# A change to a kernel

A Trainium2 kernel in Tile for eight cores. Each change is traced through the code before it is run; then its result is given, and at the end why.

## The reference

~~~python
import numpy as np
import jax
import jax.numpy as jnp
def _softmax(x, axis=-1):
    return jax.nn.softmax(x, axis=axis)
def _gelu(x):
    return jax.nn.gelu(x, approximate=True)
def _silu(x):
    return jax.nn.silu(x)
def _sigmoid(x):
    return jax.nn.sigmoid(x)
def _layernorm(x, axis=-1, eps=1e-05):
    m = jnp.mean(x, axis=axis, keepdims=True)
    v = jnp.var(x, axis=axis, keepdims=True)
    return (x - m) / jnp.sqrt(v + eps)
def _scatter_add(tgt, idx, src, axis=0):
    return tgt.at[idx].add(src)
def _segment_sum(src, seg, n):
    return jax.ops.segment_sum(src, seg, n)
kernel_name = 'mk_recurrent_d1_jaxref_r4_6749d9'
def setup_float32(seed: int=0):
    np.random.seed(seed)
    _w = jnp.asarray
    def _L0_attn_setup():
        import jax, jax.numpy as jnp
        import numpy as np
        D_MODEL = 512
        N_HEADS = 16
        HEAD_DIM = D_MODEL // N_HEADS
        SCALE = HEAD_DIM ** (-0.5)
        key = jax.random.key(0)
        ks = jax.random.split(key, 9)
        B, L, D = (4, 1024, D_MODEL)
        s = 1.0 / np.sqrt(D)
        inp = {'x': jax.random.normal(ks[0], (B, L, D), dtype=jnp.float32)}
        inp['Wq'] = jax.random.normal(ks[1], (D, D), dtype=jnp.float32) * s
        inp['bq'] = jnp.zeros((D,), dtype=jnp.float32)
        inp['Wk'] = jax.random.normal(ks[2], (D, D), dtype=jnp.float32) * s
        inp['bk'] = jnp.zeros((D,), dtype=jnp.float32)
        inp['Wv'] = jax.random.normal(ks[3], (D, D), dtype=jnp.float32) * s
        inp['bv'] = jnp.zeros((D,), dtype=jnp.float32)
        inp['Wo'] = jax.random.normal(ks[4], (D, D), dtype=jnp.float32) * s
        inp['bo'] = jnp.zeros((D,), dtype=jnp.float32)
        return inp
    _L0_attn_in = _L0_attn_setup()
    def _L0_ffn_setup():
        import jax, jax.numpy as jnp
        import numpy as np
        HIDDEN = 512
        INTER = 2048
        SCALE = 64.0
        def fwht(x):
            orig_shape = x.shape
            n = orig_shape[-1]
            x = x.reshape(-1, n)
            h = 1
            while h < n:
                x = x.reshape(-1, n // (2 * h), 2, h)
                a, b = (x[:, :, 0, :], x[:, :, 1, :])
                x = jnp.stack([a + b, a - b], axis=2).reshape(-1, n)
                h *= 2
            return (x / jnp.sqrt(jnp.asarray(n, x.dtype))).reshape(orig_shape)
        key = jax.random.key(0)
        ks = jax.random.split(key, 8)
        inp = jax.random.normal(ks[0], (4, 512, HIDDEN), dtype=jnp.float32)
        SU_ug = jnp.where(jax.random.bernoulli(ks[1], 0.5, (HIDDEN,)), 1.0, -1.0).astype(jnp.float32)
        SU_dp = jnp.where(jax.random.bernoulli(ks[2], 0.5, (INTER,)), 1.0, -1.0).astype(jnp.float32)
        Wscale_ug = jax.random.uniform(ks[3], (2 * INTER,), jnp.float32, 0.5, 1.5)
        Wscale_dp = jax.random.uniform(ks[4], (HIDDEN,), jnp.float32, 0.5, 1.5)
        W_up = jax.random.normal(ks[5], (INTER, HIDDEN), dtype=jnp.float32) * 0.02
        W_gate = jax.random.normal(ks[6], (INTER, HIDDEN), dtype=jnp.float32) * 0.02
        W_down = jax.random.normal(ks[7], (HIDDEN, INTER), dtype=jnp.float32) * 0.02
        return {'input': inp, 'SU_ug': SU_ug, 'SU_dp': SU_dp, 'Wscale_ug': Wscale_ug, 'Wscale_dp': Wscale_dp, 'W_up': W_up, 'W_gate': W_gate, 'W_down': W_down}
    _L0_ffn_in = _L0_ffn_setup()
    _d = {'L0_attn_x': _L0_attn_in['x'], 'L0_attn_Wq': _L0_attn_in['Wq'], 'L0_attn_bq': _L0_attn_in['bq'], 'L0_attn_Wk': _L0_attn_in['Wk'], 'L0_attn_bk': _L0_attn_in['bk'], 'L0_attn_Wv': _L0_attn_in['Wv'], 'L0_attn_bv': _L0_attn_in['bv'], 'L0_attn_Wo': _L0_attn_in['Wo'], 'L0_attn_bo': _L0_attn_in['bo'], 'L0_ffn_SU_ug': _L0_ffn_in['SU_ug'], 'L0_ffn_SU_dp': _L0_ffn_in['SU_dp'], 'L0_ffn_Wscale_ug': _L0_ffn_in['Wscale_ug'], 'L0_ffn_Wscale_dp': _L0_ffn_in['Wscale_dp'], 'L0_ffn_W_up': _L0_ffn_in['W_up'], 'L0_ffn_W_gate': _L0_ffn_in['W_gate'], 'L0_ffn_W_down': _L0_ffn_in['W_down']}
    _x0 = _d['L0_attn_x']
    _d['L0_attn_x'] = jax.random.normal(jax.random.fold_in(jax.random.key(0), 1), (8, 512, 512), dtype=_x0.dtype)
    del _x0
    return _d
def reference_float32(L0_attn_x, L0_attn_Wq, L0_attn_bq, L0_attn_Wk, L0_attn_bk, L0_attn_Wv, L0_attn_bv, L0_attn_Wo, L0_attn_bo, L0_ffn_SU_ug, L0_ffn_SU_dp, L0_ffn_Wscale_ug, L0_ffn_Wscale_dp, L0_ffn_W_up, L0_ffn_W_gate, L0_ffn_W_down):
    def _L0_attn_ref(x, Wq, bq, Wk, bk, Wv, bv, Wo, bo):
        import jax, jax.numpy as jnp
        import numpy as np
        D_MODEL = 512
        N_HEADS = 16
        HEAD_DIM = D_MODEL // N_HEADS
        SCALE = HEAD_DIM ** (-0.5)
        B, L, D = x.shape
        H, Hd = (N_HEADS, HEAD_DIM)
        q = jnp.einsum('bld,ed->ble', x, Wq) + bq
        k = jnp.einsum('bld,ed->ble', x, Wk) + bk
        v = jnp.einsum('bld,ed->ble', x, Wv) + bv
        phi_q = jax.nn.elu(q) + 1.0
        phi_k = jax.nn.elu(k) + 1.0
        phi_q = phi_q.reshape(B, L, H, Hd)
        phi_k = phi_k.reshape(B, L, H, Hd)
        v = v.reshape(B, L, H, Hd)
        kv_sum = jnp.cumsum(phi_k * v, axis=1)
        context = (phi_q * kv_sum).reshape(B, L, D) * SCALE
        return jnp.einsum('bld,ed->ble', context, Wo) + bo
    def _L0_ffn_ref(input, SU_ug, SU_dp, Wscale_ug, Wscale_dp, W_up, W_gate, W_down):
        import jax, jax.numpy as jnp
        import numpy as np
        HIDDEN = 512
        INTER = 2048
        SCALE = 64.0
        def fwht(x):
            orig_shape = x.shape
            n = orig_shape[-1]
            x = x.reshape(-1, n)
            h = 1
            while h < n:
                x = x.reshape(-1, n // (2 * h), 2, h)
                a, b = (x[:, :, 0, :], x[:, :, 1, :])
                x = jnp.stack([a + b, a - b], axis=2).reshape(-1, n)
                h *= 2
            return (x / jnp.sqrt(jnp.asarray(n, x.dtype))).reshape(orig_shape)
        n = SU_ug.shape[0]
        x = input.reshape(-1, n)
        x = fwht(x * SU_ug) / SCALE
        x_up = x @ W_up.T * (Wscale_ug[:INTER] * SCALE)
        x_gate = x @ W_gate.T * (Wscale_ug[INTER:] * SCALE)
        x = jax.nn.silu(x_gate) * x_up
        x = fwht(x * SU_dp) / SCALE
        x = x @ W_down.T * (Wscale_dp * SCALE)
        return x.reshape(input.shape)
    x = L0_attn_x
    xn = _layernorm(x, axis=-1)
    s = _L0_attn_ref(xn, L0_attn_Wq, L0_attn_bq, L0_attn_Wk, L0_attn_bk, L0_attn_Wv, L0_attn_bv, L0_attn_Wo, L0_attn_bo)
    g = _silu(_L0_ffn_ref(xn, L0_ffn_SU_ug, L0_ffn_SU_dp, L0_ffn_Wscale_ug, L0_ffn_Wscale_dp, L0_ffn_W_up, L0_ffn_W_gate, L0_ffn_W_down))
    x = x + s * g
    return x
_drawn_inputs = setup_float32
def setup_float32(seed=0):
    import zlib
    import numpy as np
    out = dict(_drawn_inputs(seed))
    spreads = {'L0_attn_bq': (0.0, 0.305),
     'L0_attn_bk': (0.0, 0.281),
     'L0_attn_bv': (0.0, 0.1),
     'L0_attn_bo': (0.0, 0.8)}
    factors = {}
    for name, (base, spread) in spreads.items():
        noise = np.random.default_rng([zlib.crc32(name.encode()), seed]).standard_normal(out[name].shape)
        drawn = base * np.exp(spread * noise) if base else spread * noise
        out[name] = jnp.asarray(drawn.astype(out[name].dtype))
    for name, factor in factors.items():
        out[name] = (out[name] * factor).astype(out[name].dtype)
    return out
def setup_inputs():
    return {k: jnp.asarray(v).astype(jnp.bfloat16) for k, v in setup_float32(0).items()}
def reference(**inputs):
    out = reference_float32(**{k: v.astype(jnp.float32) for k, v in inputs.items()})
    return jax.tree.map(lambda v: v.astype(jnp.bfloat16), out)
~~~

## The kernel

This version passes the check below.

~~~python
import numpy as np
import concourse.bass as bass
from concourse import mybir
from concourse.libnrt import ArmIdentity, get_dma_mask_from_physical
BF = mybir.dt.bfloat16
F32 = mybir.dt.float32
ACT = mybir.ActivationFunctionType
ALU = mybir.AluOpType
RANKS = ("core_a", "core_b", "hbm")
GROUPS = [list(range(8))]
def input_shard_spec():
    return {
        "L0_attn_x": (RANKS, None, None),
        "L0_ffn_W_up": (RANKS, None),
        "L0_ffn_W_gate": (RANKS, None),
        "L0_ffn_W_down": (RANKS, None),
        "L0_ffn_Wscale_dp": (RANKS,),
        "L0_attn_Wo": (RANKS, None),
        "L0_attn_Wq": (("core_b", "hbm"), None),
        "L0_attn_Wv": (("core_b", "hbm"), None),
    }
def _hadamard(n):
    h = np.ones((1, 1), dtype=np.float32)
    while h.shape[0] < n:
        h = np.block([[h, h], [h, -h]])
    return h
def _phys_of_rank(arm, rank):
    base = arm.logical - arm.logical % 8
    for k in range(128):
        a = ArmIdentity(k, n=128)
        if a.logical == base + rank:
            return a
    raise AssertionError("rank not found")
def kernel(tc, ins, outs):
    nc = tc.nc
    out = outs[0]
    x = ins["L0_attn_x"]
    Wq, Wk, Wv, Wo = (ins["L0_attn_W" + c] for c in "qkvo")
    bq, bk, bv, bo = (ins["L0_attn_b" + c] for c in "qkvo")
    Wup, Wgate, Wdown = ins["L0_ffn_W_up"], ins["L0_ffn_W_gate"], ins["L0_ffn_W_down"]
    SU_ug, SU_dp = ins["L0_ffn_SU_ug"], ins["L0_ffn_SU_dp"]
    Ws_ug, Ws_dp = ins["L0_ffn_Wscale_ug"], ins["L0_ffn_Wscale_dp"]
    import ml_dtypes
    consts = np.concatenate([np.eye(128, dtype=np.float32), _hadamard(128)], axis=1)
    const_dram = nc.inline_tensor(consts.astype(ml_dtypes.bfloat16), name="ident_h128")
    from contextlib import ExitStack
    ET = mybir.EngineType
    with ExitStack() as ctx:
        ctx.enter_context(tc.manual_schedule(engines={ET.PE, ET.DVE, ET.Activation, ET.Pool}))
        sb = ctx.enter_context(tc.tile_pool(name="sb", bufs=1))
        big = ctx.enter_context(tc.tile_pool(name="big", bufs=1))
        wk2 = ctx.enter_context(tc.tile_pool(name="wk2", bufs=3))
        ps = ctx.enter_context(tc.tile_pool(name="ps", bufs=5, space=bass.MemoryType.PSUM))
        ptr = ctx.enter_context(tc.tile_pool(name="ptr", bufs=3, space=bass.MemoryType.PSUM))
        def psum(shape, dt=F32):
            return ps.tile(shape, dt, name="pst", tag="pst")
        def psum_t(shape, dt=BF):
            return ptr.tile(shape, dt, name="ptt", tag="ptt")
        cst = sb.tile([128, 256], BF, name="cst")
        x_sb = sb.tile([128, 4, 512], BF, name="x_sb")
        late = ctx.enter_context(tc.tile_pool(name="late", bufs=1))
        ug_nat = late.tile([128, 5, 512], BF, name="ug_nat", tag="late")
        wk_nat = sb.tile([128, 4, 512], BF, name="wk_nat")
        qv_nat = sb.tile([128, 2, 512], BF, name="qv_nat")
        qv_send = sb.tile([128, 2, 4, 128], BF, name="qv_send")
        wqT = sb.tile([128, 4, 4, 128], BF, name="wqT")
        wvT = sb.tile([128, 4, 4, 128], BF, name="wvT")
        vecA = sb.tile([16, 128], BF, name="vecA")
        vecB = sb.tile([48, 128], BF, name="vecB")
        wsdp = sb.tile([64, 1], BF, name="wsdp")
        bo_bc = sb.tile([128, 512], BF, name="bo_bc")
        ident = cst[:, 0:128]
        had = cst[:, 128:256]
        def vrow(v):
            return v.rearrange("(r p) -> r p", p=128)
        def wrows(w):
            return w.rearrange("(j p) i -> p j i", p=128)
        def x_load(eng, t):
            eng.dma_start(x_sb[:, t, :], x[0, t * 128:(t + 1) * 128, :])
        x_load(nc.sync, 0)
        x_load(nc.scalar, 1)
        x_load(nc.sync, 2)
        nc.scalar.dma_start(cst[:], const_dram[:, :])
        x_load(nc.sync, 3)
        nc.sync.dma_start(wk_nat[:, 0:2, :], wrows(Wk[0:256, :]))
        nc.sync.dma_start(wk_nat[:, 2:4, :], wrows(Wk[256:512, :]))
        nc.sync.dma_start(qv_nat[:, 0, :], Wq[:, :])
        nc.sync.dma_start(qv_nat[:, 1, :], Wv[:, :])
        nc.sync.dma_start(vecA[0:4, :], vrow(bk))
        nc.sync.dma_start(vecA[4:8, :], vrow(bv))
        nc.sync.dma_start(vecA[8:12, :], vrow(bq))
        nc.sync.dma_start(vecA[12:16, :], vrow(SU_ug))
        for h in range(2):
            nc.sync.dma_start(ug_nat[:, 2 * h, :], Wup[h * 128:(h + 1) * 128, :])
            nc.sync.dma_start(ug_nat[:, 2 * h + 1, :], Wgate[h * 128:(h + 1) * 128, :])
        nc.sync.dma_start(vecB[0:32, :], vrow(Ws_ug))
        nc.sync.dma_start(vecB[32:48, :], vrow(SU_dp))
        nc.sync.dma_start(wsdp[:, 0:1], Ws_dp.rearrange("(p o) -> p o", o=1))
        ones = sb.tile([128, 512], F32, name="ones")
        nc.gpsimd.memset(ones[:], 1.0)
        xs = sb.tile([128, 4, 512], BF, name="xs")
        zt = xs[:, 0, :]
        nc.vector.memset(zt, 0.0)
        pw = psum([128, 512])
        for _ in range(9):
            nc.tensor.matmul(pw[:], lhsT=xs[:, 0, 0:128], rhs=zt, start=True, stop=True)
        wug = big.tile([128, 8, 4, 256], BF, name="wug", offset=0)
        wst = big.tile([128, 8, 7, 2, 128], BF, name="wst", offset=16384)
        ug_send = sb.tile([128, 4, 256], BF, name="ug_send")
        st_send = sb.tile([128, 8, 2, 128], BF, name="st_send")
        wd_all = sb.tile([128, 8, 16, 64], BF, name="wd_all")
        wd_send = sb.tile([128, 16, 64], BF, name="wd_send")
        wo_all = sb.tile([128, 8, 4, 64], BF, name="wo_all")
        wo_send = sb.tile([128, 4, 64], BF, name="wo_send")
        head_cm = tc.collective(replica_groups=GROUPS, shared_outs=[wqT[:], wvT[:], wug[:], wst[:]], sems=4)
        head = head_cm.__enter__()
        def quad_send():
            for arm in tc.SwitchCoreId([mybir.EngineType.Pool], n=128):
                rank = arm.logical % 8
                peers = [_phys_of_rank(arm, rank - rank % 4 + k) for k in range(4)]
                for m, dst in enumerate((wqT, wvT)):
                    transfers = []
                    for k, peer in enumerate(peers):
                        assert get_dma_mask_from_physical(int(arm), int(peer)) == 0xFFFF
                        transfers.append(bass.RemoteDMATransfer(
                            dma_engine_mask=0xF << (4 * k), src=qv_send[:, m],
                            dst=bass.Dst(dst[:, rank % 4], rid=peer.pa.rid, pnc=peer.pa.pnc, write_sem=head.sems[m].sem)))
                    head.remote_dma_fused(transfers)
        def ug_broadcast():
            return head.remote_dma_broadcast_einops(wug[:], ug_send[:], remote_sem=head.sems[2], repeat="R p i f -> S p R i f")
        def st_broadcast():
            return head.remote_dma_broadcast_einops(wst[:], st_send[:, 1:8], remote_sem=head.sems[3], repeat="R p m i f -> S p R m i f")
        mv = sb.tile([128, 4, 2], F32, name="mv")
        neg_half = sb.tile([128, 4], F32, name="neg_half")
        nc.gpsimd.memset(neg_half[:], -0.5)
        var = sb.tile([128, 4], F32, name="var")
        std = sb.tile([128, 2], F32, name="std")
        eps = sb.tile([128, 1], F32, name="eps")
        nc.vector.memset(eps[:], 1e-5)
        rstd = sb.tile([128, 4], F32, name="rstd")
        xn = sb.tile([128, 4, 512], BF, name="xn")
        xnT = sb.tile([128, 4, 512], BF, name="xnT")
        st = sb.tile([128, 4, 6], F32, name="st")
        def stats(t):
            nc.vector.bn_stats(st[:, t, :], x_sb[:, t, :])
        def aggr(t):
            nc.vector.bn_aggr(mv[:, t, :], st[:, t, :])
        def rsqrt_var(t0, t1):
            nc.gpsimd.tensor_scalar_add(var[:, t0:t1], mv[:, t0:t1, 1], 1e-5)
            nc.gpsimd.tensor_tensor(rstd[:, t0:t1], var[:, t0:t1], neg_half[:, t0:t1], ALU.pow)
        def xn_vector(t):
            nc.vector.tensor_scalar(xn[:, t, :], x_sb[:, t, :], mv[:, t, 0:1], rstd[:, t:t + 1], ALU.subtract, ALU.mult)
        def xn_scalar(t):
            nc.scalar.activation(xn[:, t, :], x_sb[:, t, :], ACT.Identity, bias=nmr[:, t:t + 1], scale=rstd[:, t:t + 1])
        stats(0)
        stats(1)
        aggr(0)
        aggr(1)
        nc.scalar.activation(std[:], mv[:, 0:2, 1], ACT.Sqrt, bias=eps[:])
        nc.scalar.preload_act_table(ACT.Exp)
        stats(2)
        nc.vector.reciprocal(rstd[:, 0:2], std[:])
        xn_vector(0)
        xn_vector(1)
        def evac(eng, dst, src):
            (nc.vector.tensor_copy if eng == "v" else nc.scalar.copy)(dst, src)
        def x_T(t, alloc):
            p = alloc([128, 4, 128], BF)
            for d in range(4):
                nc.tensor.transpose(p[:, d, :], xn[:, t, d * 128:(d + 1) * 128], ident)
            return p
        def w_T(nat_t, jh):
            p = psum_t([128, 4, 256])
            for j in range(2):
                for i in range(4):
                    nc.tensor.transpose(p[:, i, j * 128:(j + 1) * 128], nat_t[:, jh * 2 + j, i * 128:(i + 1) * 128], ident)
            return p
        def cols(wT, jh):
            return wT[:, :, jh * 256:(jh + 1) * 256]
        wkT = sb.tile([128, 4, 512], BF, name="wkT")
        def proj_half(p, wT, o, h):
            for i in range(4):
                nc.tensor.matmul(p[:, h * 256:(h + 1) * 256], lhsT=wT[:, i, o * 128:(o + 1) * 128],
                                 rhs=xnT[:, i, h * 256:(h + 1) * 256], start=(i == 0), stop=(i == 3))
        stats(3)
        pk0 = w_T(wk_nat, 0)
        evac("a", cols(wkT, 0), pk0[:])
        px0 = x_T(0, psum_t)
        evac("v", xnT[:, :, 0:128], px0[:])
        px1 = x_T(1, psum)
        evac("v", xnT[:, :, 128:256], px1[:])
        aggr(2)
        aggr(3)
        rsqrt_var(2, 4)
        pk1 = w_T(wk_nat, 1)
        evac("a", cols(wkT, 1), pk1[:])
        pqv = psum_t([128, 2, 4, 128])
        for m in range(2):
            for i in range(4):
                nc.tensor.transpose(pqv[:, m, i, :], qv_nat[:, m, i * 128:(i + 1) * 128], ident)
        evac("v", qv_send[:], pqv[:])
        pv = psum_t([128, 16])
        nc.tensor.transpose(pv[:], vecA[:], ident[0:16, 0:16])
        vtA = sb.tile([128, 16], F32, name="vtA")
        bp1 = sb.tile([128, 12], F32, name="bp1")
        nb = sb.tile([128, 12], F32, name="nb")
        nc.vector.tensor_copy(vtA[:], pv[:])
        nc.vector.tensor_scalar_mul(nb[:], vtA[:, 0:12], -1.0)
        quad_send()
        k0 = psum([128, 512])
        proj_half(k0, wkT, 0, 0)
        k1 = psum([128, 512])
        proj_half(k1, wkT, 1, 0)
        xn_vector(2)
        xn_vector(3)
        pu0 = w_T(ug_nat, 0)
        evac("a", ug_send[:], pu0[:])
        ug_inc = ug_broadcast()
        px2 = x_T(2, psum_t)
        evac("v", xnT[:, :, 256:384], px2[:])
        px3 = x_T(3, psum_t)
        evac("v", xnT[:, :, 384:512], px3[:])
        k2 = psum([128, 512])
        proj_half(k2, wkT, 2, 0)
        k3 = psum([128, 512])
        proj_half(k3, wkT, 3, 0)
        nc.vector.tensor_scalar_add(bp1[:], vtA[:, 0:12], 1.0)
        for d in range(4):
            nc.vector.tensor_scalar(xs[:, d, :], xnT[:, d, :], vtA[:, 12 + d:13 + d], float(512.0 ** -0.5), ALU.mult, ALU.mult)
        pu1 = w_T(ug_nat, 1)
        evac("v", st_send[:, 0:4].rearrange("p (g c) i f -> p g (c i) f", g=2),
             pu1[:].rearrange("p i (g f) -> p g i f", g=2))
        late_nat = late.tile([128, 5, 512], BF, name="late_nat", tag="late")
        wd_nat = late_nat[0:64, 0:4, :].rearrange("p a b -> p (a b)")
        wo_nat = late_nat[0:64, 4, :]
        nc.sync.dma_start(wd_nat, Wdown[:, :])
        nc.sync.dma_start(wo_nat, Wo[:, :])
        nc.sync.dma_start(bo_bc[:], bo.rearrange("(o f) -> o f", o=1).broadcast_to([128, 512]))
        xb = sb.tile([128, 4, 512], BF, name="xb")
        xhT = sb.tile([128, 4, 512], BF, name="xhT")
        def x_block(k):
            if k < 2:
                nc.vector.tensor_tensor(xb[:, 2 * k:2 * k + 2, :], xs[:, 0:2, :], xs[:, 2:4, :], (ALU.add, ALU.subtract)[k])
            else:
                nc.vector.tensor_tensor(xs[:, k - 2:4:2, :], xb[:, 0:4:2, :], xb[:, 1:4:2, :], (ALU.add, ALU.subtract)[k - 2])
        def x_had(d):
            p = psum_t([128, 512], F32)
            nc.tensor.matmul(p[:], lhsT=had, rhs=xs[:, d, :], start=True, stop=True)
            return p
        phik = sb.tile([128, 4, 512], BF, name="phik")
        phiq = sb.tile([128, 4, 512], F32, name="phiq")
        ctxT = sb.tile([128, 4, 512], BF, name="ctxT")
        cum = sb.tile([128, 4, 512], F32, name="cum")
        def proj(wT, o):
            p = psum([128, 512])
            for i in range(4):
                nc.tensor.matmul(p[:], lhsT=wT[:, o, i, :], rhs=xnT[:, i, :], start=(i == 0), stop=(i == 3))
            return p
        def phi_relu(p, c):
            m = wk2.tile([128, 512], F32, name="m", tag="a")
            nc.scalar.activation(m[:], p[:], ACT.Relu, bias=nb[:, c:c + 1], scale=-1.0)
            return m
        def phi_exp(m):
            e = wk2.tile([128, 512], F32, name="e", tag="b")
            nc.scalar.activation(e[:], m[:], ACT.Exp, scale=-1.0)
            return e
        def phi_half(p, m, e, c, h):
            cc = slice(h * 256, (h + 1) * 256)
            nc.scalar.activation(m[:, cc], p[:, cc], ACT.Relu, bias=nb[:, c:c + 1], scale=-1.0)
            nc.scalar.activation(e[:, cc], m[:, cc], ACT.Exp, scale=-1.0)
        def phi_max(dst, p, e, c):
            nc.vector.scalar_tensor_tensor(dst, p[:], bp1[:, c:c + 1], e[:], ALU.add, ALU.max)
        def v_sum(p, o):
            kv = wk2.tile([128, 512], F32, name="kv", tag="d")
            nc.vector.scalar_tensor_tensor(kv[:], p[:], vtA[:, 4 + o:5 + o], phik[:, o, :], ALU.add, ALU.mult)
            nc.vector.tensor_tensor_scan(cum[:, o, :], ones[:], kv[:], 0.0, ALU.mult, ALU.add)
        def q_ctx(o):
            nc.gpsimd.tensor_tensor(ctxT[:, o, :], phiq[:, o, :], cum[:, o, :], ALU.mult)
        wds = sb.tile([64, 2048], BF, name="wds")
        quad_inc = 16
        head.wait_inc(head.sems[0], quad_inc, acquire=[wqT[:]])
        head.wait_inc(head.sems[1], quad_inc, acquire=[wvT[:]])
        xf = sb.tile([128, 2, 2, 256], F32, name="xf")
        sf = xf[:, :, :, 0:128]
        nc.gpsimd.tensor_tensor(sf[:, 0], st_send[:, 0], st_send[:, 1], ALU.add)
        nc.gpsimd.tensor_tensor(st_send[:, 4], st_send[:, 0], st_send[:, 1], ALU.add)
        nc.gpsimd.tensor_tensor(sf[:, 1], sf[:, 0], st_send[:, 2], ALU.subtract)
        nc.gpsimd.tensor_tensor(st_send[:, 5], sf[:, 0], st_send[:, 2], ALU.subtract)
        nc.gpsimd.tensor_tensor(st_send[:, 6], st_send[:, 2], st_send[:, 0], ALU.subtract)
        nc.gpsimd.tensor_tensor(st_send[:, 7], st_send[:, 3], sf[:, 1], ALU.subtract)
        st_inc = st_broadcast()
        nc.gpsimd.tensor_scalar_mul(wds[:], wd_nat, wsdp[:, 0:1])
        head.wait_inc(head.sems[2], ug_inc, acquire=[wug[:]])
        x_block(0)
        mk0 = wk2.tile([128, 512], F32, name="m", tag="a")
        ek0 = wk2.tile([128, 512], F32, name="e", tag="b")
        mk1 = wk2.tile([128, 512], F32, name="m", tag="a")
        ek1 = wk2.tile([128, 512], F32, name="e", tag="b")
        phi_half(k0, mk0, ek0, 0, 0)
        phi_half(k1, mk1, ek1, 1, 0)
        proj_half(k0, wkT, 0, 1)
        vtB = sb.tile([128, 48], F32, name="vtB")
        phi_half(k0, mk0, ek0, 0, 1)
        proj_half(k1, wkT, 1, 1)
        phi_half(k1, mk1, ek1, 1, 1)
        phi_max(phik[:, 0, :], k0, ek0, 0)
        proj_half(k2, wkT, 2, 1)
        mk2 = phi_relu(k2, 2)
        phi_max(phik[:, 1, :], k1, ek1, 1)
        x_block(1)
        proj_half(k3, wkT, 3, 1)
        mk3 = phi_relu(k3, 3)
        ek2 = phi_exp(mk2)
        ek3 = phi_exp(mk3)
        phi_max(phik[:, 2, :], k2, ek2, 2)
        q0 = proj(wqT, 0)
        mq0 = phi_relu(q0, 8)
        q1 = proj(wqT, 1)
        phi_max(phik[:, 3, :], k3, ek3, 3)
        x_block(2)
        mq1 = phi_relu(q1, 9)
        eq0 = phi_exp(mq0)
        eq1 = phi_exp(mq1)
        phi_max(phiq[:, 0, :], q0, eq0, 8)
        x_block(3)
        q2 = proj(wqT, 2)
        mq2 = phi_relu(q2, 10)
        phi_max(phiq[:, 1, :], q1, eq1, 9)
        q3 = proj(wqT, 3)
        mq3 = phi_relu(q3, 11)
        eq2 = phi_exp(mq2)
        eq3 = phi_exp(mq3)
        pv = psum_t([128, 48])
        nc.tensor.transpose(pv[:], vecB[:], ident[0:48, 0:48])
        evac("a", vtB[:], pv[:])
        v0 = proj(wvT, 0)
        phi_max(phiq[:, 2, :], q2, eq2, 10)
        v_sum(v0, 0)
        v1 = proj(wvT, 1)
        phi_max(phiq[:, 3, :], q3, eq3, 11)
        v_sum(v1, 1)
        v2 = proj(wvT, 2)
        v_sum(v2, 2)
        for d in range(4):
            p = x_had(d)
            evac("a", xhT[:, d, :], p[:])
        nc.scalar.preload_act_table(ACT.Silu)
        v3 = proj(wvT, 3)
        v_sum(v3, 3)
        xt = xn[:].rearrange("p m (i f) -> p m i f", i=2)
        b11, b12 = xhT[:, 0:2, 0:256], xhT[:, 0:2, 256:512]
        b21, b22 = xhT[:, 2:4, 0:256], xhT[:, 2:4, 256:512]
        nc.gpsimd.tensor_tensor(xt[:, 0], b12, b11, ALU.subtract)
        nc.gpsimd.tensor_tensor(xf[:, 0], b22, b12, ALU.subtract)
        nc.gpsimd.tensor_tensor(xf[:, 1], xf[:, 0], b11, ALU.add)
        nc.gpsimd.tensor_tensor(xt[:, 3], b21, xf[:, 1], ALU.subtract)
        q_ctx(0)
        q_ctx(1)
        sudp = sb.tile([128, 16], F32, name="sudp")
        nc.vector.tensor_scalar_mul(sudp[:], vtB[:, 32:48], float(1.0 / np.sqrt(2048.0)))
        hT = sb.tile([128, 16, 512], BF, name="hT")
        def gate_mm(r):
            pg = psum([128, 512])
            for i in range(4):
                nc.tensor.matmul(pg[:], lhsT=wug[:, r, i, 128:256], rhs=xhT[:, i, :], start=(i == 0), stop=(i == 3))
            return pg
        def up_mm(r):
            pu = psum([128, 512])
            for i in range(4):
                nc.tensor.matmul(pu[:], lhsT=wug[:, r, i, 0:128], rhs=xhT[:, i, :], start=(i == 0), stop=(i == 3))
            return pu
        def gate_silu(pg, blk):
            sg = wk2.tile([128, 512], F32, name="sg", tag="a")
            nc.scalar.activation(sg[:], pg[:], ACT.Silu, scale=vtB[:, 16 + blk:17 + blk])
            return sg
        def up_mul(pu, sg, blk):
            nc.vector.scalar_tensor_tensor(hT[:, blk, :], pu[:], vtB[:, blk:blk + 1], sg[:], ALU.mult, ALU.mult)
        def ug_block(r):
            pg = gate_mm(r)
            pu = up_mm(r)
            up_mul(pu, gate_silu(pg, 2 * r), 2 * r)
        A22, A11, A12, S1, S2, S3, S4 = range(7)
        def product(dst, m, r, rhs):
            for i in range(2):
                nc.tensor.matmul(dst, lhsT=wst[:, r, m, i, :], rhs=rhs[:, i, :], start=(i == 0), stop=(i == 1))
        def pair_bank(r, m0, rhs0, m1, rhs1):
            p = psum_t([128, 2, 256], F32)
            product(p[:, 0], m0, r, rhs0)
            product(p[:, 1], m1, r, rhs1)
            return p
        def st_a(r):
            if r % 4 < 2:
                pv = wk2.tile([128, 4, 256], F32, name="pv", tag="pv", bufs=2)
            else:
                pv = cum[:, 2 * (r % 2):2 * (r % 2) + 2, :].rearrange("p a (b f) -> p (a b) f", b=2)
            uv = wk2.tile([128, 2, 256], F32, name="uv", tag="b")
            s5 = wk2.tile([128, 1, 256], F32, name="s5", tag="d")
            x16 = pair_bank(r, A11, b11, S2, xt[:, 1])
            nc.scalar.copy(pv[:, 0], x16[:, 0])
            nc.vector.tensor_tensor(uv[:, 0], x16[:, 1], pv[:, 0], ALU.add)
            x57 = pair_bank(r, S1, xt[:, 0], S3, xt[:, 2])
            nc.scalar.copy(s5[:, 0], x57[:, 0])
            nc.vector.tensor_tensor(uv[:, 1], x57[:, 1], uv[:, 0], ALU.add)
            nc.gpsimd.tensor_tensor(pv[:, 1:4:2], uv[:], s5[:].broadcast_to([128, 2, 256]), ALU.add)
            return r, pv, uv
        def st_b(state):
            r, pv, uv = state
            x23 = pair_bank(r, A12, b21, S4, b22)
            x4 = psum([128, 256])
            product(x4[:], A22, r, xt[:, 3])
            nc.vector.tensor_tensor(pv[:, 0:2], x23[:], pv[:, 0:2], ALU.add)
            sg = gate_silu(pv[:, 0:2].rearrange("p a f -> p (a f)"), 2 * r + 1)
            nc.vector.tensor_tensor(pv[:, 2], x4[:], uv[:, 1], ALU.add)
            return r, pv, sg
        def st_mul(state):
            r, pv, sg = state
            up_mul(pv[:, 2:4].rearrange("p a f -> p (a f)"), sg, 2 * r + 1)
        def down_shard_a():
            po = psum_t([128, 4, 64])
            for b in range(4):
                nc.tensor.transpose(po[:, b, :], wo_nat[:, b * 128:(b + 1) * 128], ident[0:64, 0:64])
            nc.scalar.mul(wo_send[:], po[:], float(32 ** -0.5))
            pd = psum_t([128, 16, 64])
            for b in range(16):
                nc.tensor.transpose(pd[:, b, :], wds[:, b * 128:(b + 1) * 128], ident[0:64, 0:64])
            src = sb.tile([128, 16, 64], BF, name="bfly0")
            nc.scalar.copy(src[:], pd[:])
            return src
        def butterfly(src, s):
            hstep = 1 << s
            dst = wk2.tile([128, 16, 64], BF, name="bfly", tag="c", bufs=2)
            sv = src[:].rearrange("p (a c b) f -> p a c (b f)", c=2, b=hstep)
            dv = dst[:].rearrange("p (a c b) f -> p a c (b f)", c=2, b=hstep)
            nc.gpsimd.tensor_tensor(dv[:, :, 0, :], sv[:, :, 0, :], sv[:, :, 1, :], ALU.add)
            nc.gpsimd.tensor_tensor(dv[:, :, 1, :], sv[:, :, 0, :], sv[:, :, 1, :], ALU.subtract)
            return dst
        def down_shard_b(src):
            for hh in range(2):
                p = psum_t([128, 8, 64], F32)
                nc.tensor.matmul(p[:], lhsT=had, rhs=src[:, hh * 8:(hh + 1) * 8, :], start=True, stop=True)
                nc.vector.tensor_tensor(
                    wd_send[:, hh * 8:(hh + 1) * 8, :], p[:],
                    sudp[:, hh * 8:(hh + 1) * 8].unsqueeze(2).broadcast_to([128, 8, 64]), ALU.mult)
        nc.scalar.copy(xt[:, 2], xf[:, 0])
        nc.scalar.copy(xt[:, 1], xf[:, 1])
        ug_block(0)
        ug_block(1)
        bf = down_shard_a()
        head.wait_inc(head.sems[3], st_inc, acquire=[wst[:]])
        head_cm.__exit__(None, None, None)
        mid_cm = tc.collective(replica_groups=GROUPS, shared_outs=[wo_all[:], wd_all[:]], sems=2)
        mid = mid_cm.__enter__()
        wo_inc = mid.remote_dma_broadcast_einops(wo_all[:], wo_send[:], remote_sem=mid.sems[0], repeat="R p b f -> S p R b f")
        bf = butterfly(bf, 0)
        ug_block(2)
        s_sb = wk_nat
        def o_tile(t):
            p = psum([128, 8, 64])
            for i in range(4):
                nc.tensor.matmul(p[:], lhsT=ctxT[:, i, t * 128:(t + 1) * 128], rhs=wo_all[:, :, i, :], start=(i == 0), stop=(i == 3))
            so = wk2.tile([128, 512], F32, name="so", tag="d")
            nc.scalar.copy(so[:], p[:].rearrange("p r f -> p (r f)"))
            nc.gpsimd.tensor_tensor(s_sb[:, t, :], so[:], bo_bc[:], ALU.add)
        first, second = None, None
        for r in range(8):
            cur = st_a(r)
            if r == 0:
                bf = butterfly(bf, 1)
            elif r == 1:
                q_ctx(2)
                q_ctx(3)
            elif r < 4:
                bf = butterfly(bf, r)
            if second:
                st_mul(second)
            second = st_b(first) if first else None
            first = cur
            if r < 5:
                ug_block(3 + r)
            else:
                o_tile(r - 5)
            if r == 4:
                down_shard_b(bf)
                wd_inc = mid.remote_dma_broadcast_einops(wd_all[:], wd_send[:], remote_sem=mid.sems[1], repeat="R p b f -> S p R b f")
                mid.wait_inc(mid.sems[0], wo_inc, acquire=[wo_all[:]])
        st_mul(second)
        second = st_b(first)
        st_mul(second)
        o_tile(3)
        mid.wait_inc(mid.sems[1], wd_inc, acquire=[wd_all[:]])
        mid_cm.__exit__(None, None, None)
        pieces = [(t, c, c + 256) for t in range(4) for c in (0, 256)]
        pieces[-1:] = [(3, 256, 384), (3, 384, 448), (3, 448, 512)]
        res = wkT
        for t, c0, c1 in pieces:
            n = (c1 - c0) // 64
            p = psum([128, n, 64])
            order = [2 * r for r in range(8)] + [2 * r + 1 for r in range(8)]
            for b in order:
                nc.tensor.matmul(p[:], lhsT=hT[:, b, t * 128:(t + 1) * 128], rhs=wd_all[:, c0 // 64:c1 // 64, b, :],
                                 start=(b == order[0]), stop=(b == order[-1]))
            g = wk2.tile([128, c1 - c0], BF, name="g", tag="a")
            nc.scalar.activation(g[:], p[:].rearrange("p r f -> p (r f)"), ACT.Silu)
            sg = wk2.tile([128, c1 - c0], BF, name="sgo", tag="b")
            nc.vector.tensor_tensor(sg[:], g[:], s_sb[:, t, c0:c1], ALU.mult)
            nc.vector.tensor_tensor(res[:, t, c0:c1], sg[:], x_sb[:, t, c0:c1], ALU.add)
        gath = big.tile([128, 7, 4, 512], BF, name="gath", offset=0)
        slots = []
        for k, (t, c0, c1) in enumerate(pieces):
            if t < 3:
                slots.append((k, k))
            else:
                slots.append((6, 7) if c0 == 0 else (8, 9))
        with tc.collective(replica_groups=GROUPS, shared_outs=[gath[:]], sems=10) as cc:
            for arm in tc.SwitchCoreId([mybir.EngineType.Pool], n=128):
                rank = arm.logical % 8
                dst = _phys_of_rank(arm, 0)
                def incs(ranks):
                    return sum(bin(get_dma_mask_from_physical(int(_phys_of_rank(arm, r)), int(dst))).count("1") for r in ranks)
                if rank == 0:
                    cc.wait_entry_barrier(synchronizes=[gath[:]])
                    for k, (t, c0, c1) in enumerate(pieces[:6]):
                        cc.wait_inc(cc.sems[k], incs(range(1, 8)), acquire=[gath[:, :, t, c0:c1]])
                    cc.wait_inc(cc.sems[6], incs(range(1, 4)), acquire=[gath[:, 0:3, 3, 0:256]])
                    cc.wait_inc(cc.sems[7], incs(range(4, 8)), acquire=[gath[:, 3:7, 3, 0:256]])
                    cc.wait_inc(cc.sems[8], 3 * incs(range(1, 4)), acquire=[gath[:, 0:3, 3, 256:512]])
                    cc.wait_inc(cc.sems[9], 3 * incs(range(4, 8)), acquire=[gath[:, 3:7, 3, 256:512]])
                else:
                    mask = get_dma_mask_from_physical(int(arm), int(dst))
                    for k, (t, c0, c1) in enumerate(pieces):
                        sem = cc.sems[slots[k][rank >= 4]]
                        cc.remote_dma(gath[:, rank - 1, t, c0:c1], res[:, t, c0:c1], remote_sem=sem,
                                      pid=dst.pa.pnc, routing_id=dst.pa.rid, dma_engine_mask=mask)
        pid = nc.sync.partition_id()
        with tc.If(pid == 0):
            def gather_out(r0, r1, t, c0, c1):
                nc.sync.dma_start(out[r0:r1, t * 128:(t + 1) * 128, c0:c1].rearrange("b p f -> p b f"),
                                  gath[:, r0 - 1:r1 - 1, t, c0:c1])
            def own(t, c0, c1):
                nc.sync.dma_start(out[0, t * 128:(t + 1) * 128, c0:c1], res[:, t, c0:c1])
            for t in range(3):
                gather_out(1, 8, t, 0, 256)
                own(t, 0, 512)
                gather_out(1, 8, t, 256, 512)
            own(3, 0, 256)
            gather_out(1, 4, 3, 0, 256)
            gather_out(4, 8, 3, 0, 256)
            own(3, 256, 512)
            gather_out(1, 4, 3, 256, 512)
            gather_out(4, 8, 3, 256, 512)
~~~

## The check

Each version is built for the chip and then run in the instruction-level simulator with its race detector on. The run must end, and the outputs must be finite and agree with the reference within bounds. A version can fail by a data race, a semaphore race, a deadlock, NaN or inf, wrong values, a read of memory that it has not written, or a refusal by the build. The simulator fills memory that was never written with NaN and refuses most reads of bytes that still belong to an earlier tile. Tile gives a tile its slot at its first write; tiles of one tag take their slots in the order in which the code first writes them, while other ready work may be reordered; a deadlock over slots is found when the kernel is built.

## Change 1, to the kernel above

~~~diff
--- before.py
+++ after.py
@@ -356,8 +356,7 @@
         nc.gpsimd.tensor_tensor(xt[:, 3], b21, xf[:, 1], ALU.subtract)
         q_ctx(0)
         q_ctx(1)
-        sudp = sb.tile([128, 16], F32, name="sudp")
-        nc.vector.tensor_scalar_mul(sudp[:], vtB[:, 32:48], float(1.0 / np.sqrt(2048.0)))
+        nc.vector.scalar_tensor_tensor(vtB[:, 0:16], vtB[:, 32:48], float(1.0 / np.sqrt(2048.0)), vtB[:, 0:16], ALU.mult, ALU.mult)
         hT = sb.tile([128, 16, 512], BF, name="hT")
         def gate_mm(r):
             pg = psum([128, 512])
@@ -409,9 +408,11 @@
             x4 = psum([128, 256])
             product(x4[:], A22, r, xt[:, 3])
             nc.vector.tensor_tensor(pv[:, 0:2], x23[:], pv[:, 0:2], ALU.add)
-            sg = gate_silu(pv[:, 0:2].rearrange("p a f -> p (a f)"), 2 * r + 1)
             nc.vector.tensor_tensor(pv[:, 2], x4[:], uv[:, 1], ALU.add)
-            return r, pv, sg
+            return r, pv
+        def st_silu(state):
+            r, pv = state
+            return r, pv, gate_silu(pv[:, 0:2].rearrange("p a f -> p (a f)"), 2 * r + 1)
         def st_mul(state):
             r, pv, sg = state
             up_mul(pv[:, 2:4].rearrange("p a f -> p (a f)"), sg, 2 * r + 1)
@@ -438,11 +439,7 @@
             for hh in range(2):
                 p = psum_t([128, 8, 64], F32)
                 nc.tensor.matmul(p[:], lhsT=had, rhs=src[:, hh * 8:(hh + 1) * 8, :], start=True, stop=True)
-                nc.vector.tensor_tensor(
-                    wd_send[:, hh * 8:(hh + 1) * 8, :], p[:],
-                    sudp[:, hh * 8:(hh + 1) * 8].unsqueeze(2).broadcast_to([128, 8, 64]), ALU.mult)
-        nc.scalar.copy(xt[:, 2], xf[:, 0])
-        nc.scalar.copy(xt[:, 1], xf[:, 1])
+                nc.scalar.copy(wd_send[:, hh * 8:(hh + 1) * 8, :], p[:])
         ug_block(0)
         ug_block(1)
         bf = down_shard_a()
@@ -473,19 +470,22 @@
                 bf = butterfly(bf, r)
             if second:
                 st_mul(second)
-            second = st_b(first) if first else None
+            third = st_b(first) if first else None
             first = cur
             if r < 5:
-                ug_block(3 + r)
+                n = 3 + r
+                sg = gate_silu(gate_mm(n), 2 * n)
+                second = st_silu(third) if third else None
+                up_mul(up_mm(n), sg, 2 * n)
             else:
+                second = st_silu(third)
                 o_tile(r - 5)
             if r == 4:
                 down_shard_b(bf)
                 wd_inc = mid.remote_dma_broadcast_einops(wd_all[:], wd_send[:], remote_sem=mid.sems[1], repeat="R p b f -> S p R b f")
                 mid.wait_inc(mid.sems[0], wo_inc, acquire=[wo_all[:]])
         st_mul(second)
-        second = st_b(first)
-        st_mul(second)
+        st_mul(st_silu(st_b(first)))
         o_tile(3)
         mid.wait_inc(mid.sems[1], wd_inc, acquire=[wd_all[:]])
         mid_cm.__exit__(None, None, None)
~~~

### Trace

1. Hunks in order.
 - Hunk 1: `sudp` and its multiply go. One DVE `scalar_tensor_tensor` rewrites `vtB[:, 0:16]` in place from `vtB[:, 32:48]`, 1/sqrt(2048) and `vtB[:, 0:16]`.
 - Hunk 2: `st_b` loses its Silu and returns `(r, pv)`. A new `st_silu` makes the Silu tile (tag "a") and returns three items.
 - Hunk 3: `down_shard_b` copies PSUM to `wd_send` on ScalarE instead of multiplying by `sudp` on DVE. The lines `nc.scalar.copy(xt[:, 2], xf[:, 0])` and `nc.scalar.copy(xt[:, 1], xf[:, 1])` are deleted.
 - Hunk 4: the r loop is reordered around `third`, `st_silu`, `gate_mm(n)` and `up_mm(n)` (tags "a" and "pst").
 - Hunk 5: the tail becomes `st_mul(st_silu(st_b(first)))`.

2. Hunk 1: does moving the sign and scale from the down weights to the activations keep the sum? Before, `wd_send[p, b, f]` was H(wd) times `sudp[p, b]`, and the last matmuls contract `hT[:, b, ...]` with `wd_all[..., b, :]` over p and b. A factor indexed by (p, b) can sit on either side. `up_mul` multiplies block blk by `vtB[:, blk:blk + 1]`, so the factor for block b now enters `hT[:, b, :]` once. Both `ug_block` (blk 2r) and `st_mul` (blk 2r+1) pass through `up_mul`, so all sixteen blocks are covered. The gate reads columns 16 to 31, which are untouched. The algebra holds.

3. Hunk 1 operands and order. `vtB` is F32 [128, 48] in SBUF; out, in0 and in1 are [128, 16] and start at partition 0, so the Trainium skill's warning about two SBUF inputs in different quadrants does not apply. Input and output overlap exactly, element for element. `vtB` is written by `evac("a", vtB[:], pv[:])`; Tile tracks that dependency and also orders the later `up_mul` scalar reads after the new DVE write. The first `ug_block(0)` is issued after it. `sudp` has no reader left, since hunk 3 removes its only use.

4. Hunk 3, first half. `nc.scalar.copy(wd_send[:, hh * 8:(hh + 1) * 8, :], p[:])` reads a PSUM tile [128, 8, 64] F32 (512 values, one bank) and writes BF in SBUF. ScalarE reads PSUM legally. hh = 0 covers blocks 0 to 7 and hh = 1 covers 8 to 15, so all of `wd_send` is written before the broadcast at r = 4.

5. Hunk 3, second half: who now writes `xt[:, 1]` and `xt[:, 2]`? `xt = xn[:].rearrange("p m (i f) -> p m i f", i=2)`, so `xt[:, m]` is `xn[:, m, :]`. The Pool lines that follow write `xt[:, 0]` (b12 - b11), `xf[:, 0]` (b22 - b12), `xf[:, 1]` (`xf[:, 0]` + b11) and `xt[:, 3]` (b21 - `xf[:, 1]`). Only the two deleted copies carried `xf` into slots 1 and 2. No added line in the diff writes `xt`, and none of the printed functions does either.

6. Are those slots still read? `st_a` is unchanged there: `pair_bank(r, A11, b11, S2, xt[:, 1])` and `pair_bank(r, S1, xt[:, 0], S3, xt[:, 2])`. `product` uses `rhs[:, i, :]` with i = 0, 1, a full [128, 2, 256] operand. So for every r from 0 to 7 the S2 and S3 products stream from `xn[:, 1, :]` and `xn[:, 2, :]`.

7. What do those bytes hold? `xn_vector(1)` and `xn_vector(2)` wrote them: normalised rows for tokens 128 to 255 and 256 to 383, tokens on partitions. `xn` is the single tile of its tag in the `sb` pool, so the bytes belong to the same live tile and were written. Neither the NaN fill nor the refusal for an earlier tile's bytes can fire. The DVE writes are tracked against the PE reads, so nothing is unordered. The operand is finite but is not the Strassen combination b22 - b12 + b11.

8. How far does the error go? Take r = 0. `uv[:, 0]` is the S2 product plus `pv[:, 0]`, and `uv[:, 1]` adds the S3 product. `pv[:, 1:4:2]` takes both plus `s5`, and `pv[:, 2]` takes `uv[:, 1]`. So three of the four quadrants, `pv[:, 1]`, `pv[:, 2]` and `pv[:, 3]`, carry a wrong term; `pv[:, 0]` alone stays right, being A11·b11 + A12·b21. The gate operand is `pv[:, 0:2]` and the up operand `pv[:, 2:4]`, so each odd block of `hT` is wrong: its whole up factor and the second half of its gate. That is eight of sixteen blocks for every token.

9. Is the change small? The stale `xn` has unit variance, and `xhT` is a Hadamard transform scaled by 512^-0.5 with about unit variance too, so the wrong products have the size of the right ones. The odd blocks are half of the contraction, so the FFN result moves by an amount comparable with itself. It then goes through `ACT.Silu` and is multiplied by `s_sb`, whose context sums up to 512 positions. The product `s * g` is a visible part of the output beside `x`. A bf16 tolerance would not cover that; the numeric bounds themselves are not printed.

10. Hunks 2, 4 and 5: do the slots or the order hang first?
 - r = 0: `third` is None, so `second` is None; `gate_silu(gate_mm(3), 6)` and `up_mul` run.
 - r = 1: `third = st_b` of state 0, then Silu 4·2, then `st_silu`.
 - r = 4: `st_mul` consumes state 2, `st_b` takes state 3, n = 7.
 - r = 5 to 7: `second = st_silu(third)` with `third` never None.
 - The tail multiplies state 6, then runs `st_b`, `st_silu` and `st_mul` on state 7. Each state is multiplied once.

11. Slots in that loop. Tag "a" has 3 bufs and takes two tiles a trip. In trip r the `st_mul(second)` on DVE precedes the trip's new tiles, and the ug tile of the previous trip was read by that trip's `up_mul`, so a slot always frees through earlier-issued work. Tag "pst" takes x4, the gate and the up tile per trip against 5 bufs; each is read by DVE or ScalarE instructions issued before its slot is needed again. ScalarE's `st_silu` waits for the DVE add in `st_b`, issued earlier, which waits on PE products issued earlier still. Every wait points backwards in issue order, so no cycle forms.

12. Could state `pv` be overwritten early? Tag "pv" holds r = 0, 1, 4, 5 in 2 slots; r = 4 reuses the slot of r = 0, whose `st_mul` was issued at r = 2. The `cum` halves serve r = 2, 3, 6, 7, and `q_ctx(2)` and `q_ctx(3)` at r = 1 read `cum[:, 2:4]` before r = 3 writes there. Tile orders these accesses. Nothing new comes from this.

13. Weighing. One fault stands: slots 1 and 2 of `xt` lose their only writers while `st_a` still reads them. It is certain on every schedule. The build has nothing to refuse, the run should end, and all values should stay finite. The forecast is that the output comparison fails on wrong values.

Verdict before the run: it gives wrong values (chance of passing: 3 in 100).

### Result

The version gave wrong values.

~~~text
AssertionError: relative error 3.603072e+00 > 2e-2
assert 3.603071852364971 < 0.02
~~~

## Trying a fix

Step 5 found the fault and steps 6 to 8 its reach. The message's 3.603072 against 2e-2 is what stale rows in `xt[:, 1]` and `xt[:, 2]` give. A repair must supply both operands before `st_a` reads; the copies in their old place before `ug_block(0)` do so.

~~~diff
--- before.py
+++ after.py
@@ -441,4 +441,6 @@
                 nc.tensor.matmul(p[:], lhsT=had, rhs=src[:, hh * 8:(hh + 1) * 8, :], start=True, stop=True)
                 nc.scalar.copy(wd_send[:, hh * 8:(hh + 1) * 8, :], p[:])
+        nc.scalar.copy(xt[:, 2], xf[:, 0])
+        nc.scalar.copy(xt[:, 1], xf[:, 1])
         ug_block(0)
         ug_block(1)
~~~

Both operands of S2 and S3 again hold b22 - b12 + b11 and b22 - b12, so all eight odd blocks should be right. The copies wait only for Pool work that needs earlier ScalarE copies of `xhT`, and take no new slot or space. The remaining risk is an error in the moved `SU_dp` factor, which the large error could have hidden; its indices match block for block. Chance of passing: 95 in 100.

The patched version passed the check.

The pass confirms that the two missing operands were the fault that failed the check, though neither copy was restored alone; the patched version was not run on a chip. The patch cures it and gives up only the deletion of those copies. The moved scale, `st_silu` and the reordered loop stay and pass together, none of them tested alone. The copies could also stand right after the Pool line that writes `xt[:, 3]`.

## Why change 1 failed

The deciding rule comes from the code: each Strassen product must stream its own combination, here b22 - b12 + b11 for S2 and b22 - b12 for S3. Before the change, the two ScalarE copies issued ahead of `ug_block(0)` supplied both, and Tile ordered the PE reads behind them. A chip would compute the same wrong sums.

The trace in hindsight. Steps 5 and 6 decided it, finding the readers left without writers; step 8 carries the error to the odd blocks correctly. Step 11 is false in its counts: "takes two tiles a trip" holds for r = 1 to 4 only, since r = 0 and r = 5 to 7 take one tag "a" tile. Its "x4, the gate and the up tile per trip" also holds for r = 1 to 4 only: r = 0 has no x4, and r = 5 to 7 take x4 and the `o_tile` bank. Steps 1 and 10 also name a hunk 5, but the diff prints four hunks, and the tail belongs to the fourth. Step 2 leaves the even blocks to `ug_block`, which now covers only 0, 2 and 4; blocks 6 to 14 reach `up_mul` directly from the loop, so all sixteen are still covered. None of these changes the outcome. The tolerance left open in step 9 is settled: 2e-2. The patched version keeps both the in-place product in `vtB` and the reordered loop, so neither the algebra of steps 2 and 3 nor the slots of step 11 hid a second failure.

To carry over. When a change removes copies along with a block it replaces, look for later reads of each copy's destination under every view name; here `xt` aliases `xn`, so stale finite data hides the loss from the NaN fill, and only the comparison with the reference shows it.
